# A change to a kernel

A Trainium2 kernel in raw Bass. Each change is traced through the code before it is run; then its result is given, and at the end why.

## The inputs

The reference program's inputs, by name, type and shape:

~~~text
x: float32 [32, 128, 128]
cond_1024: float32 [32, 128]
L0_cond_Wx: float32 [128, 512]
L0_cond_Wh: float32 [128, 512]
L0_cond_b: float32 [512]
L0_ffn_norm_weight: float32 [128]
L0_ffn_router_w: float32 [8, 128]
L0_ffn_sw1: float32 [128, 512]
L0_ffn_sb1: float32 [512]
L0_ffn_sw2: float32 [512, 128]
L0_ffn_sb2: float32 [128]
L0_ffn_ew1: float32 [8, 128, 512]
L0_ffn_eb1: float32 [8, 512]
L0_ffn_ew2: float32 [8, 512, 128]
L0_ffn_eb2: float32 [8, 128]
~~~

## The kernel

This version passes the check below. Parts that the changes do not touch are left out, as marked.

~~~python
import concourse.bass as bass
from concourse import mybir
from contextlib import ExitStack
F32 = mybir.dt.float32
F32R = mybir.dt.float32r
ALU = mybir.AluOpType
ACT = mybir.ActivationFunctionType
AX = mybir.AxisListType
N = 32
T = 128
D = 128
HID = 512
E = 8
X = E + 1
KT = HID // 128
GATES = 4
GS = 128 // N
STEPS = 16
TOK = STEPS * N
NG = STEPS // GS
CHUNKS = T // STEPS
TILES = X * KT
LEAD = 2
LAG = 3
ZB = 3
RING = 6
EPS_RMS = 1e-8
EPS_TOP = 1e-6
ROW_B1 = 0
ROW_B2 = ROW_B1 + TILES
ROW_NW = ROW_B2 + X
ROW_RW = ROW_NW + 1
ROW_H0 = ROW_RW + E
ROWS = ROW_H0 + N
def wait(eng, sem, value):
    if not isinstance(value, int) or value > 0:
        eng.wait_ge(sem, value)
def tiles_at(l):
    return range(TILES * (l - LEAD) // STEPS, TILES * (l - LEAD + 1) // STEPS)
class Segment:
    def __init__(self, ffn, lstm, base, first=False, last=False, tail=False, has_final=True):
        self.ffn, self.lstm, self.base = ffn, lstm, base
        self.first, self.last, self.tail = first, last, tail
# ... lines 44 to 48 left out
        for l in self.steps:
            if self.transposes_x(l):
                self.spare.append(("xt", l // GS + 1))
            if l == STEPS and not tail:
                self.spare.append(("stats", 0))
            if l == STEPS + 1 and not tail:
                self.spare.append(("scale", 0))
            if l == LEAD + 1 and has_final:
                self.spare.append(("final", 0))
            if l == LEAD + 1 and ffn is not None:
                self.spare.append(("comb", 0))
    def first_layer(self, l):
        if self.ffn is None:
            return []
        return list(range(LAG if l == LEAD else 0)) + [j + LAG for j in tiles_at(l) if j + LAG < TILES]
    def held_back(self, l):
        return self.first_layer(l)[-1:] if l >= LEAD else []
    def weighed_at(self, l):
        if self.ffn is None:
            return []
        return [j // KT - 1 for j in tiles_at(l) if j >= KT and j % KT == 1] + [X - 1] * (l == STEPS + LEAD - 1)
    def has_step(self, l):
        return not self.tail and not (self.last and l >= STEPS)
    def transposes_x(self, l):
        return not self.tail and l % GS == 0 and not (self.last and l // GS + 1 >= NG)
    def primes(self, l):
        return not self.tail and l % GS == 2 and not (self.last and l // GS + 1 >= NG)
    def use(self, name, k=0):
        return self.base + self.spare.index((name, k))
    def step(self, l):
        return self.lstm * STEPS + l
    def group(self, l):
        return self.lstm * NG + l // GS
def adaln_ffn_kernel(nc, x, cond, Wx, Wh, b, nw, rw, sw1, sb1, sw2, sb2, ew1, eb1, ew2, eb2, out):
    ctx = ExitStack()
    with ctx:
        def sb(name, shape, dt=F32):
            return ctx.enter_context(nc.sbuf_tensor(name, shape, dt))
        def ps(name):
            return ctx.enter_context(nc.psum_tensor(name, [128, 512], F32))
        def sem(name):
            return ctx.enter_context(nc.semaphore(name))
        x_group = [sb(f"x_group{s}", [128, D]) for s in range(2)]
        x_hi, x_lo = sb("x_hi", [D, 128], F32R), sb("x_lo", [D, 128], F32R)
        x_res = sb("x_res", [128, NG, D])
        out_sb = sb("out_sb", [128, NG, D])
        wx_raw, wh_raw = sb("wx_raw", [D, GATES * D]), sb("wh_raw", [D, GATES * D])
        wx, wh = sb("wx", [D, GATES * D]), sb("wh", [D, GATES * D])
        wx_hi, wx_lo = sb("wx_hi", [D, GATES * D], F32R), sb("wx_lo", [D, GATES * D], F32R)
        b_rows = sb("b_rows", [64, D])
        b_scale = sb("b_scale", [64, 1])
        b_scaled = sb("b_scaled", [64, D])
# ... lines 101 to 104 left out
        gates = [sb(f"gates{s}", [128, GATES + 1, N]) for s in range(2)]
        uv = sb("uv", [128, 2, N])
        tanh_c = sb("tanh_c", [128, N])
        hs = sb("hs", [128, (STEPS + LEAD) * N])
        h_sq = sb("h_sq", [128, TOK])
        params_in = sb("params_in", [ROWS, D])
        params = sb("params", [D, ROWS])
        h_init = sb("h_init", [128, N])
        nw_half = sb("nw_half", [128, 1])
        rw_half = sb("rw_half", [128, E])
        ident, ones = sb("ident", [128, 128]), sb("ones", [128, 1])
        before = sb("before", [128, E, E])
        minus_half = sb("minus_half", [128, NG])
        stats = sb("stats", [128, NG, 1 + E])
        var, rms = sb("var", [128, NG]), sb("rms", [128, NG])
        logits, probs = sb("logits", [128, NG, E]), sb("probs", [128, NG, E])
        above, equal = sb("above", [128, NG, E, E]), sb("equal", [128, NG, E, E])
# ... lines 122 to 125 left out
        comb_bc = sb("comb_bc", [128, E, TOK])
        xn = sb("xn", [128, TOK])
        xn_hi, xn_lo = sb("xn_hi", [128, TOK], F32R), sb("xn_lo", [128, TOK], F32R)
        w_raw = [sb(f"w_raw{x_}", [128, 2, HID]) for x_ in range(X)]
        w_hi = sb("w_hi", [128, X, 2, HID], F32R)
        w_lo = sb("w_lo", [128, X, 2, HID], F32R)
        h_full = [sb(f"h_full{s}", [128, TOK]) for s in range(RING)]
# ... lines 133 to 136 left out
        gate_ps = [ps(f"gate_ps{s}") for s in range(2)]
        z_ps = [ps(f"z_ps{s}") for s in range(ZB)]
        eo_ps = [ps(f"eo_ps{s}") for s in range(2)]
        spare_ps = ps("spare_ps")
# ... lines 141 to 144 left out
        s_wlstm = sem("lstm_weights_dma")
        s_brow = sem("b_rows_dma")
        s_w = [sem(f"w_dma{x_}") for x_ in range(X)]
        s_x_hi = sem("x_hi_done")
        s_x = [sem(f"x_group_dma{s}") for s in range(2)]
        s_res = sem("x_res_dma")
        s_out = sem("out_dma")
        s_setup = sem("setup_dve")
        s_wx = sem("wx_scaled")
        s_spare = sem("spare_written")
        s_spare_read = sem("spare_read")
        s_gates = sem("gates_summed")
        s_gates_act = sem("gates_tanh")
        s_uv = sem("uv_done")
        s_c = sem("cell_done")
        s_tanh_c = sem("tanh_c_done")
        s_h = sem("h_done")
        s_w_hi = sem("w_hi_done")
        s_w_split = sem("w_split_done")
        s_z = sem("z_done")
# ... lines 165 to 168 left out
        s_wt = sem("weighted_done")
        s_acc = sem("acc_done")
        s_sq = sem("h_sq_done")
        s_var = sem("var_done")
        s_rms = sem("rms_done")
        s_logits = sem("logits_done")
        s_probs = sem("probs_done")
# ... lines 176 to 180 left out
        s_row = sem("comb_rows_dma")
        s_bc = [sem(f"comb_bc_dma{s}") for s in range(2)]
        ROUTE = 7
        SETUP = 7
        block = ctx.enter_context(nc.Block())
        intro = Segment(None, 0, 0, first=True, has_final=False)
        early = Segment(0, 1, len(intro.spare), has_final=False)
        loop_base = early.base + len(early.spare)
        loop_uses = len(Segment(1, 2, 0).spare)
        LOOP_END = CHUNKS - 2
# ... lines 191 to 194 left out
        FINAL_USE = outro.base + len(outro.spare)
        def run(eng, segment):
            segment(intro)
            segment(early)
            with eng.Fori(1, LOOP_END) as i:
                segment(looped(i))
            segment(late)
            segment(outro)
        comb_dram = nc.dram_tensor("comb_scratch", (CHUNKS, E * TOK), F32, kind="Internal").ap()
# ... lines 204 to 207 left out
        def _(sp):
            def load_group(q, slot):
                for t in range(GS):
                    sp.dma_start(x_group[slot][t * N:(t + 1) * N, :], x_by_group[q, t]).then_inc(s_x[slot], 16)
# ... lines 212 to 222 left out
            load_group(0, 0)
            sp.dma_start(wx_raw[:, :], Wx).then_inc(s_wlstm, 16)
            sp.dma_start(wh_raw[:, :], Wh).then_inc(s_wlstm, 16)
            sp.wait_ge(s_zeroed, 1)
            for r in (0, 32):
                sp.dma_start(b_rows[r:r + GATES, :], b.rearrange("(g p) -> g p", p=128)).then_inc(s_brow, 16)
            load_group(1, 1)
            for n in range(X):
                w1, w2 = (sw1, sw2) if n == 0 else (ew1[n - 1], ew2[n - 1])
                sp.dma_start(w_raw[n][:, 0, :], w1).then_inc(s_w[n], 16)
                sp.dma_start(w_raw[n][:, 1, :].rearrange("p (j o) -> p j o", j=KT),
                             w2.rearrange("(j p) o -> p j o", p=128)).then_inc(s_w[n], 16)
            def segment(g):
                if g.first:
                    sp.wait_ge(s_spare, g.use("xt", 0) + 1)
                    load_group(2, 0)
                for l in g.steps:
                    if l == LEAD + 1 and g.ffn is not None:
                        if g.has_final:
                            sp.wait_ge(s_spare_read, g.use("final") + 1)
                            store(g.ffn - 1)
                        load_residual(g.ffn)
                        sp.wait_ge(s_spare_read, g.use("comb") + 1)
                        sp.dma_start(comb_dram[g.ffn].rearrange("(r t) -> r t", t=128), comb_rows[:, :]).then_inc(s_row, 16)
                        sp.wait_ge(s_row, (g.ffn + 1) * 16)
                        for half in range(2):
                            wait(sp, s_wt, g.ffn * X - (0 if half else E // 2))
                            sp.dma_start(comb_bc[:, half * E // 2:(half + 1) * E // 2, :].rearrange("p e t -> p (e t)"),
                                         comb_dram[g.ffn, half * E // 2 * TOK:(half + 1) * E // 2 * TOK].partition_broadcast(128)
                                         ).then_inc(s_bc[half], 16)
                    if g.transposes_x(l) and not g.last:
                        k = l // GS + 1
                        wait(sp, s_spare, g.use("xt", k) + 1)
                        load_group(g.group(l) + 3, k % 2)
            run(sp, segment)
            sp.wait_ge(s_spare_read, FINAL_USE + 1)
            store(CHUNKS - 1)
            sp.wait_ge(s_out, 16 * GS * CHUNKS)
        @block.gpsimd
        def _(pool):
            count = [0]
            def ordered(ins):
                count[0] += 1
                ins.then_inc(s_const_step, 1)
                pool.wait_ge(s_const_step, count[0])
# ... lines 268 to 284 left out
            pool.wait_ge(s_consts, 3)
            def squares(g, k):
                pool.wait_ge(s_h, g.step(GS * k + GS))
                cols = slice(k * 128, (k + 1) * 128)
                nc.gpsimd.tensor_tensor(h_sq[:, cols], hs[:, cols], hs[:, cols], ALU.mult).then_inc(s_sq, 1)
            def segment(g):
                for l in g.steps:
                    if not g.tail and l % GS == GS - 1 and l < STEPS:
                        squares(g, l // GS)
                    for n in g.weighed_at(l):
                            if n > 0:
                                pool.wait_ge(s_wt, g.ffn * X + n + 1)
                                wait(pool, s_acc, g.ffn * E + n - 1)
                                nc.gpsimd.tensor_tensor(acc[:, :], acc[:, :], weighted[n % 2][:, :], ALU.add).then_inc(s_acc, 1)
                    if not g.tail and l == STEPS:
                        pool.wait_ge(s_var, g.lstm + 1)
                        nc.gpsimd.tensor_tensor(rms[:, :], var[:, :], minus_half[:, :], ALU.pow).then_inc(s_rms, 1)
                        pool.wait_ge(s_rms, g.lstm + 1)
                        nc.gpsimd.tensor_tensor(logits[:, :, :], stats[:, :, 1:1 + E],
                                                rms[:, :].unsqueeze(2).broadcast_to([128, NG, E]), ALU.mult).then_inc(s_logits, 1)
                    if not g.tail and l == STEPS + 1:
                        pool.wait_ge(s_route, g.lstm * ROUTE + 2)
                        nc.gpsimd.tensor_tensor(equal[:, :, :, :], equal[:, :, :, :],
                                                before[:, :, :].unsqueeze(1).broadcast_to([128, NG, E, E]), ALU.mult).then_inc(s_masked, 1)
                        pool.wait_ge(s_masked, g.lstm * 2 + 1)
                        nc.gpsimd.tensor_tensor(above[:, :, :, :], above[:, :, :, :], equal[:, :, :, :], ALU.add).then_inc(s_masked, 1)
            run(pool, segment)
        @block.scalar
        def _(act):
            act.wait_ge(s_wlstm, 32)
            S = (GATES - 1) * D
            for dst in (wx, wx_hi):
                nc.scalar.mul(dst[:, 0:S], wx_raw[:, 0:S], 0.5)
                nc.scalar.mul(dst[:, S:], wx_raw[:, S:], 1.0)
            nc.scalar.mul(wh[:, 0:S], wh_raw[:, 0:S], 0.25)
            nc.scalar.mul(wh[:, S:], wh_raw[:, S:], 0.5).then_inc(s_wx, 1)
            def relu(g, j):
                J = g.ffn * TILES + j
                act.wait_ge(s_z, J + 1)
                wait(act, s_l2, J - RING + 1)
                bias = params[:, ROW_B1 + j:ROW_B1 + j + 1]
                if j % 2 == 0:
                    nc.scalar.activation(h_hi[j % RING][:, :], z_ps[j % ZB][:, :], ACT.Relu, bias=bias)
                nc.scalar.activation(h_full[j % RING][:, :], z_ps[j % ZB][:, :], ACT.Relu, bias=bias).then_inc(s_hf, 1)
            def segment(g):
                for l in g.steps:
                    if g.has_step(l):
                        s = g.step(l)
                        act.wait_ge(s_gates, s + 1)
                        nc.scalar.activation(gates[l % 2][:, 0:GATES, :],
                                             gate_ps[(l // GS) % 2][:, :].rearrange("p (g t n) -> p g t n", g=GATES, n=N)[:, :, l % GS, :],
                                             ACT.Tanh).then_inc(s_gates_act, 1)
                    for j in g.held_back(l - 1):
                        relu(g, j)
                    if g.has_step(l):
                        act.wait_ge(s_c, s + 1)
                        nc.scalar.activation(tanh_c[:, :], gates[(l + 1) % 2][:, GATES, :], ACT.Tanh, scale=0.5).then_inc(s_tanh_c, 1)
                    if g.first:
                        n, w = l // 2, l % 2
                        act.wait_ge(s_w[n], 32)
                        nc.scalar.copy(w_hi[:, n, w, :], w_raw[n][:, w, :]).then_inc(s_w_hi, 1)
                    for j in g.first_layer(l)[:-1]:
                        relu(g, j)
                    if not g.tail and l == STEPS:
                        act.wait_ge(s_logits, g.lstm + 1)
                        nc.scalar.activation(probs[:, :, :], logits[:, :, :], ACT.Sigmoid).then_inc(s_probs, 1)
            run(act, segment)
        @block.vector
        def _(dve):
            setup = [0]
            def ordered(ins):
                setup[0] += 1
                ins.then_inc(s_setup, 1)
                dve.wait_ge(s_setup, setup[0])
            dve.wait_ge(s_spare, intro.use("params") + 1)
            ordered(nc.vector.tensor_copy(params[:, :], spare_ps[:, 0:ROWS]))
            nc.vector.tensor_scalar(h_init[:, :], params[:, ROW_H0:ROW_H0 + N], 2.0, None, ALU.mult).then_inc(s_spare_read, 1)
            ordered(nc.vector.tensor_scalar(nw_half[:, :], params[:, ROW_NW:ROW_NW + 1], 0.5, None, ALU.mult))
            dve.wait_ge(s_spare, intro.use("xt", 0) + 1)
            ordered(nc.vector.tensor_copy(x_hi[:, :], spare_ps[:, 0:128]))
            nc.vector.tensor_tensor(x_lo[:, :], spare_ps[:, 0:128], x_hi[:, :].bitcast(F32), ALU.subtract).then_inc(s_spare_read, 1)
            dve.wait_ge(s_wx, 1)
            nc.vector.tensor_tensor(wx_lo[:, :], wx[:, :], wx_hi[:, :].bitcast(F32), ALU.subtract)
            dve.wait_ge(s_brow, 32)
            dve.wait_ge(s_consts, 3)
            ordered(nc.vector.tensor_scalar(b_scaled[:, :], b_rows[:, :], b_scale[:, 0:1], None, ALU.mult))
            ordered(nc.vector.tensor_copy(b_round[:, :], b_scaled[:, :]))
            nc.vector.tensor_copy(gate_maskr[:, :, :], gate_mask[:, :, :])
            nc.vector.tensor_copy(b_parts[0:32, :], b_scaled[0:32, :])
            ordered(nc.vector.tensor_tensor(b_parts[32:64, :], b_scaled[32:64, :], b_round[32:64, :].bitcast(F32), ALU.subtract))
            ordered(nc.vector.tensor_scalar(rw_half[:, :], params[:, ROW_RW:ROW_RW + E], nw_half[:, 0:1], None, ALU.mult))
            assert setup[0] == SETUP
            def split(g, j):
                J = g.ffn * TILES + j
                dve.wait_ge(s_hf, J + 1)
                if j % 2:
                    nc.vector.tensor_copy(h_hi[j % RING][:, :], h_full[j % RING][:, :]).then_inc(s_hi, 1)
                    dve.wait_ge(s_hi, g.ffn * (TILES // 2) + j // 2 + 1)
                nc.vector.tensor_tensor(h_lo[j % RING][:, :], h_full[j % RING][:, :],
                                        h_hi[j % RING][:, :].bitcast(F32), ALU.subtract).then_inc(s_lo, 1)
            def weigh(g, n):
                dve.wait_ge(s_l2, g.ffn * TILES + (n + 1) * KT)
                b2 = params[:, ROW_B2 + n:ROW_B2 + n + 1]
                if n == 0:
                    nc.vector.tensor_scalar(acc[:, :], eo_ps[0][:, :], b2, None, ALU.add).then_inc(s_wt, 1)
                else:
                    dve.wait_ge(s_bc[(n - 1) // (E // 2)], (g.ffn + 1) * 16)
                    wait(dve, s_acc, g.ffn * E + n - 2)
                    nc.vector.scalar_tensor_tensor(weighted[n % 2][:, :], eo_ps[n % 2][:, :], b2, comb_bc[:, n - 1, :],
                                                   ALU.add, ALU.mult).then_inc(s_wt, 1)
            def final(ffn, use):
                dve.wait_ge(s_spare, use + 1)
                dve.wait_ge(s_res, 16 * GS * (ffn + 1))
                wait(dve, s_out, 16 * GS * ffn)
                nc.vector.tensor_tensor(out_sb[:, :, :], spare_ps[:, :].rearrange("p (g d) -> p g d", g=NG),
                                        x_res[:, :, :], ALU.add).then_inc(s_spare_read, 1)
            def split_xn(g):
                c = g.lstm
                wait(dve, s_z, c * TILES)
                nc.vector.tensor_copy(xn_hi[:, :], xn[:, :]).then_inc(s_xhi, 1)
                dve.wait_ge(s_xhi, c + 1)
                nc.vector.tensor_tensor(xn_lo[:, :], xn[:, :], xn_hi[:, :].bitcast(F32), ALU.subtract).then_inc(s_xlo, 1)
            def compare(g):
                dve.wait_ge(s_probs, g.lstm + 1)
                other = probs[:, :, :].unsqueeze(2).broadcast_to([128, NG, E, E])
                own = probs[:, :, :].unsqueeze(3).broadcast_to([128, NG, E, E])
                nc.vector.tensor_tensor(above[:, :, :, :], other, own, ALU.is_gt).then_inc(s_route, 1)
                nc.vector.tensor_tensor(equal[:, :, :, :], other, own, ALU.is_equal).then_inc(s_route, 1)
            def choose(c):
                n = [2]
                def ordered(ins):
                    n[0] += 1
                    ins.then_inc(s_route, 1)
                    dve.wait_ge(s_route, c * ROUTE + n[0])
# ... lines 419 to 427 left out
            def segment(g):
                for l in g.steps:
                    if g.has_step(l):
                        s, now, nxt = g.step(l), gates[l % 2], gates[(l + 1) % 2]
                        dve.wait_ge(s_gates_act, s + 1)
                        wait(dve, s_c, s)
                        nc.vector.scalar_tensor_tensor(uv[:, :, :], now[:, 0:2, :], 1.0, now[:, 3:5, :], ALU.add, ALU.mult).then_inc(s_uv, 1)
                        dve.wait_ge(s_uv, s + 1)
                        nc.vector.scalar_tensor_tensor(nxt[:, GATES, :], uv[:, 1, :], 0.5, uv[:, 0, :], ALU.mult, ALU.add).then_inc(s_c, 1)
                    for j in g.held_back(l - 1):
                        split(g, j)
                    if g.has_step(l):
                        dve.wait_ge(s_tanh_c, s + 1)
                        nc.vector.scalar_tensor_tensor(hs[:, l * N:(l + 1) * N], now[:, 2, :], 1.0, tanh_c[:, :], ALU.add, ALU.mult).then_inc(s_h, 1)
                    if g.transposes_x(l):
                        wait(dve, s_spare, g.use("xt", l // GS + 1) + 1)
                        nc.vector.tensor_copy(x_hi[:, :], spare_ps[:, 0:128]).then_inc(s_x_hi, 1)
                        dve.wait_ge(s_x_hi, g.group(l) + 1)
                        nc.vector.tensor_tensor(x_lo[:, :], spare_ps[:, 0:128], x_hi[:, :].bitcast(F32), ALU.subtract).then_inc(s_spare_read, 1)
                    if not g.tail and l == STEPS:
                        dve.wait_ge(s_spare, g.use("stats") + 1)
                        nc.vector.tensor_copy(stats[:, :, :], spare_ps[:, 0:NG * (1 + E)].rearrange("p (g k) -> p g k", g=NG)).then_inc(s_spare_read, 1)
                        dve.wait_ge(s_spare_read, g.use("stats") + 1)
                        nc.vector.tensor_scalar(var[:, :], stats[:, :, 0], 1.0 / (4 * D), EPS_RMS, ALU.mult, ALU.add).then_inc(s_var, 1)
                    if not g.tail and l == STEPS + 1:
                        dve.wait_ge(s_spare, g.use("scale") + 1)
                        nc.vector.scalar_tensor_tensor(xn[:, :], hs[:, 0:TOK], nw_half[:, 0:1], spare_ps[:, :], ALU.mult, ALU.mult).then_inc(s_spare_read, 1)
                        dve.wait_ge(s_spare_read, g.use("scale") + 1)
                        if g.has_step(l):
                            nc.vector.tensor_copy(hs[:, 0:LEAD * N], hs[:, TOK:TOK + LEAD * N])
                    if l == LEAD + 1 and g.has_final:
                        final(g.ffn - 1, g.use("final"))
                    if g.first:
                        n, w = l // 2, l % 2
                        dve.wait_ge(s_w_hi, l + 1)
                        nc.vector.tensor_tensor(w_lo[:, n, w, :], w_raw[n][:, w, :], w_hi[:, n, w, :].bitcast(F32), ALU.subtract).then_inc(s_w_split, 1)
                    if not g.tail and l == STEPS + 1:
                        split_xn(g)
                    for j in g.first_layer(l)[:-1]:
                        split(g, j)
                    if l == LEAD and g.ffn is not None:
                        choose(g.ffn)
                    if l == LEAD + 1 and g.ffn is not None:
                        dve.wait_ge(s_spare, g.use("comb") + 1)
                        nc.vector.tensor_copy(comb_rows[:, :], spare_ps[0:E * NG, 0:128]).then_inc(s_spare_read, 1)
                    for n in g.weighed_at(l):
                        weigh(g, n)
                    if not g.tail and l == STEPS + 1:
                        compare(g)
            run(dve, segment)
            final(CHUNKS - 1, FINAL_USE)
        @block.tensor
        def _(pe):
            def to_spare(g_use):
                wait(pe, s_spare_read, g_use)
            def transpose_x(q_slot, q_use, waits):
                pe.wait_ge(s_x[q_slot], waits)
                to_spare(q_use)
                nc.tensor.transpose(spare_ps[:, 0:128], x_group[q_slot][:, :], ident[:, :]).then_inc(s_spare, 1)
            def prime(q_bank):
                bank = gate_ps[q_bank]
                nc.tensor.matmul(bank[:, :], b_parts[:, :], gate_maskr[:, :, :].rearrange("p g c -> p (g c)"), start=True, stop=False,
                                 skip_group_check=True)
                for k in range(GATES):
                    for w, moving in ((wx_hi, x_hi), (wx_lo, x_hi), (wx_hi, x_lo)):
                        nc.tensor.matmul(bank[:, k * 128:(k + 1) * 128], w[:, k * D:(k + 1) * D], moving[:, :], start=False, stop=False,
                                         skip_group_check=True)
            def lstm_step(g, l):
                s = g.step(l)
                if g.first and l == 0:
                    h = h_init[:, :]
                else:
                    wait(pe, s_h, s)
                    prev = l - 1 if (l > LEAD or g.first) else STEPS + LEAD - 1
                    h = hs[:, prev * N:(prev + 1) * N]
                bank = gate_ps[(l // GS) % 2]
                for k in range(GATES):
                    c0 = k * 128 + (l % GS) * N
                    last = nc.tensor.matmul(bank[:, c0:c0 + N], wh[:, k * D:(k + 1) * D], h, start=False, stop=(l % GS == GS - 1),
                                            skip_group_check=True)
                last.then_inc(s_gates, 1)
            def layer1(g, j):
                J = g.ffn * TILES + j
                n, k = j // KT, j % KT
                if j == 0:
                    pe.wait_ge(s_xlo, g.ffn + 1)
                wait(pe, s_hf, J - ZB + 1)
                if isinstance(g.ffn, int) and g.ffn == 0 and k == 0:
# ... lines 516 to 520 left out
            def layer2(g, j):
                J = g.ffn * TILES + j
# ... lines 523 to 532 left out
            def broadcast_columns(src):
                for k in range(NG):
                    last = nc.tensor.transpose(spare_ps[:, k * 128:(k + 1) * 128], src(k).broadcast_to([128, 128]), ident[:, :])
                last.then_inc(s_spare, 1)
            def final(ffn, use):
                pe.wait_ge(s_acc, E * (ffn + 1))
                to_spare(use)
                for k in range(NG):
                    last = nc.tensor.transpose(spare_ps[:, k * 128:(k + 1) * 128], acc[:, k * 128:(k + 1) * 128], ident[:, :])
                last.then_inc(s_spare, 1)
            def segment(g):
                if g.first:
                    pe.wait_ge(s_consts, 3)
                    pe.wait_ge(s_params_in, 7 * 16)
                    nc.tensor.transpose(spare_ps[:, 0:ROWS], params_in[:, :], ident[0:ROWS, 0:ROWS]).then_inc(s_spare, 1)
                    transpose_x(0, g.use("xt", 0), 16 * GS)
                    pe.wait_ge(s_setup, SETUP)
                    pe.wait_ge(s_wx, 1)
                    wait(pe, s_spare_read, g.use("xt", 0) + 1)
                    prime(0)
                for l in g.steps:
                    k = l // GS + 1
                    if g.has_step(l):
                        lstm_step(g, l)
                    if g.transposes_x(l):
                        transpose_x(k % 2, g.use("xt", k), (g.lstm * (NG // 2) + k // 2 + 1) * (16 * GS))
                    if g.primes(l):
                        if g.first or l > LEAD:
                            wait(pe, s_spare_read, g.use("xt", k) + 1)
                        prime(k % 2)
                    if not g.tail and l == STEPS:
                        pe.wait_ge(s_sq, NG * (g.lstm + 1))
                        to_spare(g.use("stats"))
                        for q in range(NG):
                            cols, c0 = slice(q * 128, (q + 1) * 128), q * (1 + E)
                            nc.tensor.matmul(spare_ps[:, c0:c0 + 1], h_sq[:, cols], ones[:, :], start=True, stop=True)
                            last = nc.tensor.matmul(spare_ps[:, c0 + 1:c0 + 1 + E], hs[:, cols], rw_half[:, :], start=True, stop=True)
                        last.then_inc(s_spare, 1)
                    if not g.tail and l == STEPS + 1:
                        pe.wait_ge(s_rms, g.lstm + 1)
                        to_spare(g.use("scale"))
                        broadcast_columns(lambda k: rms[:, k:k + 1])
                    if l == LEAD + 1 and g.has_final:
                        final(g.ffn - 1, g.use("final"))
                    if g.ffn is not None:
                        if l == LEAD:
                            for j in range(LAG):
                                layer1(g, j)
                        for j in tiles_at(l):
                            if j + LAG < TILES:
                                layer1(g, j + LAG)
                            layer2(g, j)
                    if l == LEAD + 1 and g.ffn is not None:
                        pe.wait_ge(s_comb, g.ffn + 1)
                        to_spare(g.use("comb"))
                        nc.tensor.transpose(spare_ps[0:E * NG, 0:128], comb[:, :, :].rearrange("p e g -> p (e g)"), ident[:, :]).then_inc(s_spare, 1)
            run(pe, segment)
            final(CHUNKS - 1, FINAL_USE)
_INS = ['x', 'cond_1024', 'L0_cond_Wx', 'L0_cond_Wh', 'L0_cond_b', 'L0_ffn_norm_weight', 'L0_ffn_router_w', 'L0_ffn_sw1',
        'L0_ffn_sb1', 'L0_ffn_sw2', 'L0_ffn_sb2', 'L0_ffn_ew1', 'L0_ffn_eb1', 'L0_ffn_ew2', 'L0_ffn_eb2']
_OUTS = [((N, T, D), 'float32')]
def kernel(**inputs):
# ... lines 595 to 600 left out
    for name in _INS:
        a = _np.ascontiguousarray(inputs[name])
        arrays[f"in_{name}_dram"] = a
        args.append(nc.dram_tensor(f"in_{name}_dram", a.shape, _mybir.dt.from_np(a.dtype), kind="ExternalInput").ap())
    for i, (shape, dtype) in enumerate(_OUTS):
        dt = _mybir.dt.from_np(_np.dtype(dtype))
        args.append(nc.dram_tensor(f"out_{i}_dram", shape, dt, kind="ExternalOutput").ap())
# ... lines 608 to 611 left out
~~~

## The check

Each version is built for the chip and then run in the instruction-level simulator with its race detector on. The run must end, and the outputs must be finite and agree with the reference within bounds. A version can fail by a data race, a semaphore race, a deadlock, NaN or inf, wrong values, a read of memory that it has not written, or a refusal by the build. The simulator fills memory that was never written with NaN and refuses most reads of bytes that still belong to an earlier tile. The race detector takes semaphore waits and drains, with what follows from them, as order. Queue order serves between TensorE's matmuls and transposes, except in the row-tile case below; on another engine it does not order a compute instruction's write after an earlier compute instruction's read, whatever the distance. It also counts as data races, when nothing orders them, two engines on one PSUM bank and 32-partition quadrant, reads included; two matmuls from different row tiles of one tiling mode into one bank and quadrant; and two Pool instructions in which different Q7 cores both read or both write the same 16 partitions, the cores being counted from each operand's start partition. A wait on an engine's compute instruction covers its earlier compute instructions. Most reads of SBUF or PSUM bytes last written under another tensor's name are refused, padding included.

## Change 1, to the kernel above

~~~diff
--- before.py
+++ after.py
@@ -3,6 +3,8 @@
 from contextlib import ExitStack
 F32 = mybir.dt.float32
 F32R = mybir.dt.float32r
+BF16 = mybir.dt.bfloat16
+F16 = mybir.dt.float16
 ALU = mybir.AluOpType
 ACT = mybir.ActivationFunctionType
 AX = mybir.AxisListType
@@ -20,10 +22,12 @@
 NG = STEPS // GS
 CHUNKS = T // STEPS
 TILES = X * KT
-LEAD = 2
+LEAD = 4
 LAG = 3
 ZB = 3
+WRING = 5
 RING = 6
+H_SCALE = 2.0 ** 12
 EPS_RMS = 1e-8
 EPS_TOP = 1e-6
 ROW_B1 = 0
@@ -49,9 +53,9 @@
         for l in self.steps:
             if self.transposes_x(l):
                 self.spare.append(("xt", l // GS + 1))
-            if l == STEPS and not tail:
+            if l == STEPS + 1 and not tail:
                 self.spare.append(("stats", 0))
-            if l == STEPS + 1 and not tail:
+            if l == STEPS + 2 and not tail:
                 self.spare.append(("scale", 0))
             if l == LEAD + 1 and has_final:
                 self.spare.append(("final", 0))
@@ -72,7 +76,7 @@
     def transposes_x(self, l):
         return not self.tail and l % GS == 0 and not (self.last and l // GS + 1 >= NG)
     def primes(self, l):
-        return not self.tail and l % GS == 2 and not (self.last and l // GS + 1 >= NG)
+        return self.transposes_x(l - 2)
     def use(self, name, k=0):
         return self.base + self.spare.index((name, k))
     def step(self, l):
@@ -89,12 +93,13 @@
         def sem(name):
             return ctx.enter_context(nc.semaphore(name))
         x_group = [sb(f"x_group{s}", [128, D]) for s in range(2)]
-        x_hi, x_lo = sb("x_hi", [D, 128], F32R), sb("x_lo", [D, 128], F32R)
+        x_t = sb("x_t", [D, 128])
         x_res = sb("x_res", [128, NG, D])
         out_sb = sb("out_sb", [128, NG, D])
         wx_raw, wh_raw = sb("wx_raw", [D, GATES * D]), sb("wh_raw", [D, GATES * D])
         wx, wh = sb("wx", [D, GATES * D]), sb("wh", [D, GATES * D])
-        wx_hi, wx_lo = sb("wx_hi", [D, GATES * D], F32R), sb("wx_lo", [D, GATES * D], F32R)
+        wh_parts = sb("wh_parts", [D, 3, GATES * D], BF16)
+        wh_rest = sb("wh_rest", [D, 2, GATES * D])
         b_rows = sb("b_rows", [64, D])
         b_scale = sb("b_scale", [64, 1])
         b_scaled = sb("b_scaled", [64, D])
@@ -105,17 +110,22 @@
         gates = [sb(f"gates{s}", [128, GATES + 1, N]) for s in range(2)]
         uv = sb("uv", [128, 2, N])
         tanh_c = sb("tanh_c", [128, N])
+        o_scaled = sb("o_scaled", [128, N])
         hs = sb("hs", [128, (STEPS + LEAD) * N])
+        h_a, h_b = sb("h_a", [128, (STEPS + LEAD) * N], F16), sb("h_b", [128, (STEPS + LEAD) * N], F16)
+        rw_parts = sb("rw_parts", [128, 3, E], BF16)
+        rw_rest = sb("rw_rest", [128, 2, E])
         h_sq = sb("h_sq", [128, TOK])
         params_in = sb("params_in", [ROWS, D])
         params = sb("params", [D, ROWS])
         h_init = sb("h_init", [128, N])
-        nw_half = sb("nw_half", [128, 1])
-        rw_half = sb("rw_half", [128, E])
+        nw_scaled = sb("nw_scaled", [128, 1])
+        rw_scaled = sb("rw_scaled", [128, E])
         ident, ones = sb("ident", [128, 128]), sb("ones", [128, 1])
         before = sb("before", [128, E, E])
         minus_half = sb("minus_half", [128, NG])
-        stats = sb("stats", [128, NG, 1 + E])
+        stats = sb("stats", [128, NG, 1 + 3 * E])
+        raw_logits = sb("raw_logits", [128, NG, E])
         var, rms = sb("var", [128, NG]), sb("rms", [128, NG])
         logits, probs = sb("logits", [128, NG, E]), sb("probs", [128, NG, E])
         above, equal = sb("above", [128, NG, E, E]), sb("equal", [128, NG, E, E])
@@ -126,7 +136,7 @@
         comb_bc = sb("comb_bc", [128, E, TOK])
         xn = sb("xn", [128, TOK])
         xn_hi, xn_lo = sb("xn_hi", [128, TOK], F32R), sb("xn_lo", [128, TOK], F32R)
-        w_raw = [sb(f"w_raw{x_}", [128, 2, HID]) for x_ in range(X)]
+        w_raw = [sb(f"w_raw{x_}", [128, 2, HID]) for x_ in range(WRING)]
         w_hi = sb("w_hi", [128, X, 2, HID], F32R)
         w_lo = sb("w_lo", [128, X, 2, HID], F32R)
         h_full = [sb(f"h_full{s}", [128, TOK]) for s in range(RING)]
@@ -145,7 +155,6 @@
         s_wlstm = sem("lstm_weights_dma")
         s_brow = sem("b_rows_dma")
         s_w = [sem(f"w_dma{x_}") for x_ in range(X)]
-        s_x_hi = sem("x_hi_done")
         s_x = [sem(f"x_group_dma{s}") for s in range(2)]
         s_res = sem("x_res_dma")
         s_out = sem("out_dma")
@@ -158,6 +167,9 @@
         s_uv = sem("uv_done")
         s_c = sem("cell_done")
         s_tanh_c = sem("tanh_c_done")
+        s_o = sem("o_scaled_done")
+        s_hs = sem("hs_done")
+        s_wh = sem("wh_split")
         s_h = sem("h_done")
         s_w_hi = sem("w_hi_done")
         s_w_split = sem("w_split_done")
@@ -169,6 +181,7 @@
         s_wt = sem("weighted_done")
         s_acc = sem("acc_done")
         s_sq = sem("h_sq_done")
+        s_raw = sem("raw_logits_done")
         s_var = sem("var_done")
         s_rms = sem("rms_done")
         s_logits = sem("logits_done")
@@ -181,7 +194,8 @@
         s_row = sem("comb_rows_dma")
         s_bc = [sem(f"comb_bc_dma{s}") for s in range(2)]
         ROUTE = 7
-        SETUP = 7
+        SETUP = 6
+        SPLIT3 = 5
         block = ctx.enter_context(nc.Block())
         intro = Segment(None, 0, 0, first=True, has_final=False)
         early = Segment(0, 1, len(intro.spare), has_final=False)
@@ -227,11 +241,13 @@
             for r in (0, 32):
                 sp.dma_start(b_rows[r:r + GATES, :], b.rearrange("(g p) -> g p", p=128)).then_inc(s_brow, 16)
             load_group(1, 1)
-            for n in range(X):
+            def load_expert(n):
                 w1, w2 = (sw1, sw2) if n == 0 else (ew1[n - 1], ew2[n - 1])
-                sp.dma_start(w_raw[n][:, 0, :], w1).then_inc(s_w[n], 16)
-                sp.dma_start(w_raw[n][:, 1, :].rearrange("p (j o) -> p j o", j=KT),
+                sp.dma_start(w_raw[n % WRING][:, 0, :], w1).then_inc(s_w[n], 16)
+                sp.dma_start(w_raw[n % WRING][:, 1, :].rearrange("p (j o) -> p j o", j=KT),
                              w2.rearrange("(j p) o -> p j o", p=128)).then_inc(s_w[n], 16)
+            for n in range(WRING):
+                load_expert(n)
             def segment(g):
                 if g.first:
                     sp.wait_ge(s_spare, g.use("xt", 0) + 1)
@@ -250,6 +266,10 @@
                             sp.dma_start(comb_bc[:, half * E // 2:(half + 1) * E // 2, :].rearrange("p e t -> p (e t)"),
                                          comb_dram[g.ffn, half * E // 2 * TOK:(half + 1) * E // 2 * TOK].partition_broadcast(128)
                                          ).then_inc(s_bc[half], 16)
+                    n = WRING + l // 2 - 1
+                    if g.first and l % 2 == 0 and WRING <= n < X:
+                        sp.wait_ge(s_w_split, 2 * (n - WRING + 1))
+                        load_expert(n)
                     if g.transposes_x(l) and not g.last:
                         k = l // GS + 1
                         wait(sp, s_spare, g.use("xt", k) + 1)
@@ -296,13 +316,14 @@
                                 pool.wait_ge(s_wt, g.ffn * X + n + 1)
                                 wait(pool, s_acc, g.ffn * E + n - 1)
                                 nc.gpsimd.tensor_tensor(acc[:, :], acc[:, :], weighted[n % 2][:, :], ALU.add).then_inc(s_acc, 1)
-                    if not g.tail and l == STEPS:
+                    if not g.tail and l == STEPS + 1:
                         pool.wait_ge(s_var, g.lstm + 1)
                         nc.gpsimd.tensor_tensor(rms[:, :], var[:, :], minus_half[:, :], ALU.pow).then_inc(s_rms, 1)
                         pool.wait_ge(s_rms, g.lstm + 1)
-                        nc.gpsimd.tensor_tensor(logits[:, :, :], stats[:, :, 1:1 + E],
+                        pool.wait_ge(s_raw, g.lstm + 1)
+                        nc.gpsimd.tensor_tensor(logits[:, :, :], raw_logits[:, :, :],
                                                 rms[:, :].unsqueeze(2).broadcast_to([128, NG, E]), ALU.mult).then_inc(s_logits, 1)
-                    if not g.tail and l == STEPS + 1:
+                    if not g.tail and l == STEPS + 2:
                         pool.wait_ge(s_route, g.lstm * ROUTE + 2)
                         nc.gpsimd.tensor_tensor(equal[:, :, :, :], equal[:, :, :, :],
                                                 before[:, :, :].unsqueeze(1).broadcast_to([128, NG, E, E]), ALU.mult).then_inc(s_masked, 1)
@@ -313,11 +334,10 @@
         def _(act):
             act.wait_ge(s_wlstm, 32)
             S = (GATES - 1) * D
-            for dst in (wx, wx_hi):
-                nc.scalar.mul(dst[:, 0:S], wx_raw[:, 0:S], 0.5)
-                nc.scalar.mul(dst[:, S:], wx_raw[:, S:], 1.0)
-            nc.scalar.mul(wh[:, 0:S], wh_raw[:, 0:S], 0.25)
-            nc.scalar.mul(wh[:, S:], wh_raw[:, S:], 0.5).then_inc(s_wx, 1)
+            nc.scalar.mul(wx[:, 0:S], wx_raw[:, 0:S], 0.5)
+            nc.scalar.mul(wx[:, S:], wx_raw[:, S:], 1.0)
+            nc.scalar.mul(wh[:, 0:S], wh_raw[:, 0:S], 0.5 / H_SCALE)
+            nc.scalar.mul(wh[:, S:], wh_raw[:, S:], 1.0 / H_SCALE).then_inc(s_wx, 1)
             def relu(g, j):
                 J = g.ffn * TILES + j
                 act.wait_ge(s_z, J + 1)
@@ -339,13 +359,13 @@
                     if g.has_step(l):
                         act.wait_ge(s_c, s + 1)
                         nc.scalar.activation(tanh_c[:, :], gates[(l + 1) % 2][:, GATES, :], ACT.Tanh, scale=0.5).then_inc(s_tanh_c, 1)
-                    if g.first:
+                    if g.first and l < 2 * X:
                         n, w = l // 2, l % 2
                         act.wait_ge(s_w[n], 32)
-                        nc.scalar.copy(w_hi[:, n, w, :], w_raw[n][:, w, :]).then_inc(s_w_hi, 1)
+                        nc.scalar.copy(w_hi[:, n, w, :], w_raw[n % WRING][:, w, :]).then_inc(s_w_hi, 1)
                     for j in g.first_layer(l)[:-1]:
                         relu(g, j)
-                    if not g.tail and l == STEPS:
+                    if not g.tail and l == STEPS + 2:
                         act.wait_ge(s_logits, g.lstm + 1)
                         nc.scalar.activation(probs[:, :, :], logits[:, :, :], ACT.Sigmoid).then_inc(s_probs, 1)
             run(act, segment)
@@ -358,13 +378,10 @@
                 dve.wait_ge(s_setup, setup[0])
             dve.wait_ge(s_spare, intro.use("params") + 1)
             ordered(nc.vector.tensor_copy(params[:, :], spare_ps[:, 0:ROWS]))
-            nc.vector.tensor_scalar(h_init[:, :], params[:, ROW_H0:ROW_H0 + N], 2.0, None, ALU.mult).then_inc(s_spare_read, 1)
-            ordered(nc.vector.tensor_scalar(nw_half[:, :], params[:, ROW_NW:ROW_NW + 1], 0.5, None, ALU.mult))
+            nc.vector.tensor_scalar(h_init[:, :], params[:, ROW_H0:ROW_H0 + N], H_SCALE, None, ALU.mult).then_inc(s_spare_read, 1)
+            ordered(nc.vector.tensor_scalar(nw_scaled[:, :], params[:, ROW_NW:ROW_NW + 1], 1.0 / H_SCALE, None, ALU.mult))
             dve.wait_ge(s_spare, intro.use("xt", 0) + 1)
-            ordered(nc.vector.tensor_copy(x_hi[:, :], spare_ps[:, 0:128]))
-            nc.vector.tensor_tensor(x_lo[:, :], spare_ps[:, 0:128], x_hi[:, :].bitcast(F32), ALU.subtract).then_inc(s_spare_read, 1)
-            dve.wait_ge(s_wx, 1)
-            nc.vector.tensor_tensor(wx_lo[:, :], wx[:, :], wx_hi[:, :].bitcast(F32), ALU.subtract)
+            nc.vector.tensor_copy(x_t[:, :], spare_ps[:, 0:128]).then_inc(s_spare_read, 1)
             dve.wait_ge(s_brow, 32)
             dve.wait_ge(s_consts, 3)
             ordered(nc.vector.tensor_scalar(b_scaled[:, :], b_rows[:, :], b_scale[:, 0:1], None, ALU.mult))
@@ -372,8 +389,23 @@
             nc.vector.tensor_copy(gate_maskr[:, :, :], gate_mask[:, :, :])
             nc.vector.tensor_copy(b_parts[0:32, :], b_scaled[0:32, :])
             ordered(nc.vector.tensor_tensor(b_parts[32:64, :], b_scaled[32:64, :], b_round[32:64, :].bitcast(F32), ALU.subtract))
-            ordered(nc.vector.tensor_scalar(rw_half[:, :], params[:, ROW_RW:ROW_RW + E], nw_half[:, 0:1], None, ALU.mult))
+            ordered(nc.vector.tensor_scalar(rw_scaled[:, :], params[:, ROW_RW:ROW_RW + E], nw_scaled[:, 0:1], None, ALU.mult))
             assert setup[0] == SETUP
+            n = [0]
+            def split3(parts, rest, whole):
+                def step(ins):
+                    n[0] += 1
+                    ins.then_inc(s_wh, 1)
+                    dve.wait_ge(s_wh, n[0])
+                step(nc.vector.tensor_copy(parts[:, 0, :], whole))
+                step(nc.vector.tensor_tensor(rest[:, 0, :], whole, parts[:, 0, :], ALU.subtract))
+                step(nc.vector.tensor_copy(parts[:, 1, :], rest[:, 0, :]))
+                step(nc.vector.tensor_tensor(rest[:, 1, :], rest[:, 0, :], parts[:, 1, :], ALU.subtract))
+                step(nc.vector.tensor_copy(parts[:, 2, :], rest[:, 1, :]))
+            dve.wait_ge(s_wx, 1)
+            split3(wh_parts, wh_rest, wh[:, :])
+            split3(rw_parts, rw_rest, rw_scaled[:, :])
+            assert n[0] == 2 * SPLIT3
             def split(g, j):
                 J = g.ffn * TILES + j
                 dve.wait_ge(s_hf, J + 1)
@@ -400,6 +432,7 @@
                                         x_res[:, :, :], ALU.add).then_inc(s_spare_read, 1)
             def split_xn(g):
                 c = g.lstm
+                dve.wait_ge(s_spare_read, g.use("scale") + 1)
                 wait(dve, s_z, c * TILES)
                 nc.vector.tensor_copy(xn_hi[:, :], xn[:, :]).then_inc(s_xhi, 1)
                 dve.wait_ge(s_xhi, c + 1)
@@ -434,34 +467,40 @@
                         nc.vector.scalar_tensor_tensor(uv[:, :, :], now[:, 0:2, :], 1.0, now[:, 3:5, :], ALU.add, ALU.mult).then_inc(s_uv, 1)
                         dve.wait_ge(s_uv, s + 1)
                         nc.vector.scalar_tensor_tensor(nxt[:, GATES, :], uv[:, 1, :], 0.5, uv[:, 0, :], ALU.mult, ALU.add).then_inc(s_c, 1)
+                        nc.vector.tensor_scalar(o_scaled[:, :], now[:, 2, :], 1.0, H_SCALE / 2, ALU.add, ALU.mult).then_inc(s_o, 1)
                     for j in g.held_back(l - 1):
                         split(g, j)
                     if g.has_step(l):
                         dve.wait_ge(s_tanh_c, s + 1)
-                        nc.vector.scalar_tensor_tensor(hs[:, l * N:(l + 1) * N], now[:, 2, :], 1.0, tanh_c[:, :], ALU.add, ALU.mult).then_inc(s_h, 1)
+                        dve.wait_ge(s_o, s + 1)
+                        cols = slice(l * N, (l + 1) * N)
+                        nc.vector.tensor_tensor(h_a[:, cols], o_scaled[:, :], tanh_c[:, :], ALU.mult)
+                        nc.vector.tensor_tensor(hs[:, cols], o_scaled[:, :], tanh_c[:, :], ALU.mult).then_inc(s_hs, 1)
+                        dve.wait_ge(s_hs, s + 1)
+                        nc.vector.tensor_tensor(h_b[:, cols], hs[:, cols], h_a[:, cols], ALU.subtract).then_inc(s_h, 1)
                     if g.transposes_x(l):
                         wait(dve, s_spare, g.use("xt", l // GS + 1) + 1)
-                        nc.vector.tensor_copy(x_hi[:, :], spare_ps[:, 0:128]).then_inc(s_x_hi, 1)
-                        dve.wait_ge(s_x_hi, g.group(l) + 1)
-                        nc.vector.tensor_tensor(x_lo[:, :], spare_ps[:, 0:128], x_hi[:, :].bitcast(F32), ALU.subtract).then_inc(s_spare_read, 1)
-                    if not g.tail and l == STEPS:
+                        nc.vector.tensor_copy(x_t[:, :], spare_ps[:, 0:128]).then_inc(s_spare_read, 1)
+                    if not g.tail and l == STEPS + 1:
                         dve.wait_ge(s_spare, g.use("stats") + 1)
-                        nc.vector.tensor_copy(stats[:, :, :], spare_ps[:, 0:NG * (1 + E)].rearrange("p (g k) -> p g k", g=NG)).then_inc(s_spare_read, 1)
+                        nc.vector.tensor_copy(stats[:, :, :], spare_ps[:, 0:NG * (1 + 3 * E)].rearrange("p (g k) -> p g k", g=NG)).then_inc(s_spare_read, 1)
                         dve.wait_ge(s_spare_read, g.use("stats") + 1)
-                        nc.vector.tensor_scalar(var[:, :], stats[:, :, 0], 1.0 / (4 * D), EPS_RMS, ALU.mult, ALU.add).then_inc(s_var, 1)
-                    if not g.tail and l == STEPS + 1:
+                        nc.vector.tensor_scalar(var[:, :], stats[:, :, 0], 1.0 / (D * H_SCALE * H_SCALE), EPS_RMS, ALU.mult, ALU.add).then_inc(s_var, 1)
+                        nc.vector.tensor_reduce(raw_logits[:, :, :], stats[:, :, 1:].rearrange("p g (k e) -> p g e k", k=3),
+                                                AX.X, ALU.add).then_inc(s_raw, 1)
+                    if not g.tail and l == STEPS + 2:
                         dve.wait_ge(s_spare, g.use("scale") + 1)
-                        nc.vector.scalar_tensor_tensor(xn[:, :], hs[:, 0:TOK], nw_half[:, 0:1], spare_ps[:, :], ALU.mult, ALU.mult).then_inc(s_spare_read, 1)
-                        dve.wait_ge(s_spare_read, g.use("scale") + 1)
-                        if g.has_step(l):
-                            nc.vector.tensor_copy(hs[:, 0:LEAD * N], hs[:, TOK:TOK + LEAD * N])
+                        nc.vector.scalar_tensor_tensor(xn[:, :], hs[:, 0:TOK], nw_scaled[:, 0:1], spare_ps[:, :], ALU.mult, ALU.mult).then_inc(s_spare_read, 1)
+                    if l == STEPS + LEAD - 1 and g.has_step(l):
+                        for state in (hs, h_a, h_b):
+                            nc.vector.tensor_copy(state[:, 0:LEAD * N], state[:, TOK:TOK + LEAD * N])
                     if l == LEAD + 1 and g.has_final:
                         final(g.ffn - 1, g.use("final"))
-                    if g.first:
+                    if g.first and l < 2 * X:
                         n, w = l // 2, l % 2
                         dve.wait_ge(s_w_hi, l + 1)
-                        nc.vector.tensor_tensor(w_lo[:, n, w, :], w_raw[n][:, w, :], w_hi[:, n, w, :].bitcast(F32), ALU.subtract).then_inc(s_w_split, 1)
-                    if not g.tail and l == STEPS + 1:
+                        nc.vector.tensor_tensor(w_lo[:, n, w, :], w_raw[n % WRING][:, w, :], w_hi[:, n, w, :].bitcast(F32), ALU.subtract).then_inc(s_w_split, 1)
+                    if not g.tail and l == STEPS + 3:
                         split_xn(g)
                     for j in g.first_layer(l)[:-1]:
                         split(g, j)
@@ -472,7 +511,7 @@
                         nc.vector.tensor_copy(comb_rows[:, :], spare_ps[0:E * NG, 0:128]).then_inc(s_spare_read, 1)
                     for n in g.weighed_at(l):
                         weigh(g, n)
-                    if not g.tail and l == STEPS + 1:
+                    if not g.tail and l == STEPS + 2:
                         compare(g)
             run(dve, segment)
             final(CHUNKS - 1, FINAL_USE)
@@ -489,22 +528,28 @@
                 nc.tensor.matmul(bank[:, :], b_parts[:, :], gate_maskr[:, :, :].rearrange("p g c -> p (g c)"), start=True, stop=False,
                                  skip_group_check=True)
                 for k in range(GATES):
-                    for w, moving in ((wx_hi, x_hi), (wx_lo, x_hi), (wx_hi, x_lo)):
-                        nc.tensor.matmul(bank[:, k * 128:(k + 1) * 128], w[:, k * D:(k + 1) * D], moving[:, :], start=False, stop=False,
-                                         skip_group_check=True)
+                    nc.tensor.matmul(bank[:, k * 128:(k + 1) * 128], wx[:, k * D:(k + 1) * D], x_t[:, :], start=False, stop=False,
+                                     skip_group_check=True)
             def lstm_step(g, l):
                 s = g.step(l)
+                bank = gate_ps[(l // GS) % 2]
                 if g.first and l == 0:
-                    h = h_init[:, :]
-                else:
-                    wait(pe, s_h, s)
-                    prev = l - 1 if (l > LEAD or g.first) else STEPS + LEAD - 1
-                    h = hs[:, prev * N:(prev + 1) * N]
-                bank = gate_ps[(l // GS) % 2]
+                    for k in range(GATES):
+                        c0 = k * 128
+                        last = nc.tensor.matmul(bank[:, c0:c0 + N], wh[:, k * D:(k + 1) * D], h_init[:, :], start=False, stop=False,
+                                                skip_group_check=True)
+                    last.then_inc(s_gates, 1)
+                    return
+                wait(pe, s_h, s)
+                if g.first and l == 1:
+                    pe.wait_ge(s_wh, SPLIT3)
+                prev = l - 1 if (l > LEAD or g.first) else STEPS + LEAD - 1
+                cols = slice(prev * N, (prev + 1) * N)
                 for k in range(GATES):
                     c0 = k * 128 + (l % GS) * N
-                    last = nc.tensor.matmul(bank[:, c0:c0 + N], wh[:, k * D:(k + 1) * D], h, start=False, stop=(l % GS == GS - 1),
-                                            skip_group_check=True)
+                    for w, h in ((0, h_a), (1, h_a), (2, h_a), (0, h_b), (1, h_b)):
+                        last = nc.tensor.matmul(bank[:, c0:c0 + N], wh_parts[:, w, k * D:(k + 1) * D], h[:, cols], start=False,
+                                                stop=(l % GS == GS - 1), skip_group_check=True)
                 last.then_inc(s_gates, 1)
             def layer1(g, j):
                 J = g.ffn * TILES + j
@@ -557,18 +602,21 @@
                     if g.transposes_x(l):
                         transpose_x(k % 2, g.use("xt", k), (g.lstm * (NG // 2) + k // 2 + 1) * (16 * GS))
                     if g.primes(l):
-                        if g.first or l > LEAD:
-                            wait(pe, s_spare_read, g.use("xt", k) + 1)
+                        wait(pe, s_spare_read, g.use("xt", k) + 1)
                         prime(k % 2)
-                    if not g.tail and l == STEPS:
+                    if not g.tail and l == STEPS + 1:
                         pe.wait_ge(s_sq, NG * (g.lstm + 1))
+                        if g.first:
+                            pe.wait_ge(s_wh, 2 * SPLIT3)
                         to_spare(g.use("stats"))
                         for q in range(NG):
-                            cols, c0 = slice(q * 128, (q + 1) * 128), q * (1 + E)
+                            cols, c0 = slice(q * 128, (q + 1) * 128), q * (1 + 3 * E)
                             nc.tensor.matmul(spare_ps[:, c0:c0 + 1], h_sq[:, cols], ones[:, :], start=True, stop=True)
-                            last = nc.tensor.matmul(spare_ps[:, c0 + 1:c0 + 1 + E], hs[:, cols], rw_half[:, :], start=True, stop=True)
+                            parts = rw_parts[:, :, :].rearrange("p k e -> p (k e)")
+                            nc.tensor.matmul(spare_ps[:, c0 + 1:c0 + 1 + 3 * E], h_a[:, cols], parts, start=True, stop=False)
+                            last = nc.tensor.matmul(spare_ps[:, c0 + 1:c0 + 1 + 3 * E], h_b[:, cols], parts, start=False, stop=True)
                         last.then_inc(s_spare, 1)
-                    if not g.tail and l == STEPS + 1:
+                    if not g.tail and l == STEPS + 2:
                         pe.wait_ge(s_rms, g.lstm + 1)
                         to_spare(g.use("scale"))
                         broadcast_columns(lambda k: rms[:, k:k + 1])
~~~

### Trace

1. The diff, in order.
 - Constants: BF16 and F16, LEAD 2 to 4, WRING 5, H_SCALE.
 - Segment: stats moves to STEPS+1, scale to STEPS+2, and `primes(l)` becomes `transposes_x(l - 2)`.
 - Buffers: x_t replaces x_hi/x_lo; wh_parts, wh_rest, o_scaled, h_a, h_b, rw_parts, rw_rest and raw_logits are new; stats is wider; w_raw has 5 slots.
 - Semaphores: s_x_hi goes; s_o, s_hs, s_wh and s_raw come. SETUP is 6, SPLIT3 is 5.
 - SP: `load_expert` through the ring.
 - Pool: rms/logits at l=17, mask at l=18.
 - ACT: rescaled weights, w_raw ring, sigmoid at l=18.
 - DVE: `split3`, o_scaled, h_a/hs/h_b, x_t copy, stats/reduce, scale, state copy at l=19, split_xn at 19, compare at 18.
 - PE: one fp32 product per gate in prime, five products per gate in the step, stats with rw_parts, later stats and scale.

2. Range of l. The line defining `self.steps` is left out. `prev = l - 1 if (l > LEAD or g.first) else STEPS + LEAD - 1` makes the first l of a non-first segment LEAD. `step(l)` is lstm*16+l, and the gate semaphores must advance once per step. So intro runs 0..19 (steps 0..19) and early runs 4..19 (steps 20..35). A non-first segment running l=3 would repeat step lstm*16+3, which the previous segment already ran as its l=19.

3. Do primes fit LEAD=4? Intro transposes at 0,4,8,12,16 and primes at 2,6,10,14,18. At 18, k=5 gives bank 1, and early's l=4 uses bank (4//4)%2=1. Early primes at 6,10,14,18. Each prime waits for the x_t copy by `wait(pe, s_spare_read, g.use("xt", k) + 1)`. The next x_t write waits for a transpose queued behind the previous prime, so both directions are ordered.

4. Setup. `ordered` is called for params, nw_scaled, b_scaled, b_round, b_parts and rw_scaled: 6, matching SETUP. Two split3 calls give 10 on s_wh, each step waited. PE reads wh_parts from l=1 behind s_wh≥5, and rw_parts at l=17 behind s_wh≥10. At l=0 it reads fp32 wh after s_wx. Each new buffer is written before it is read.

5. Ring of experts. At l=2,4,6,8, n=5,6,7,8, waiting for s_w_split 2,4,6,8. Expert 5 reuses slot 0; count 2 means both halves of expert 0 are subtracted, and those subtractions waited for ACT's copies. `l < 2 * X` limits the splits to 18, so n stays at most 8. The last load waits for 8 splits, which DVE reaches at l=7 without needing expert 8.

6. Recurrence on DVE. o_scaled is followed by s_o≥s+1 before use. h_a and hs are followed by s_hs≥s+1, and that wait also covers the earlier h_a. h_b then increments s_h, which PE awaits. The next o_scaled write follows the s_hs wait, which covers its readers. ACT rewrites tanh_c only after s_c of the next step, also later. Magnitude: |h| stays within 4096, inside fp16. Operands are SBUF, and one-byte or PSUM write rules are not touched.

7. State copy at l=19. Before the change, the copy followed a wait on a later DVE instruction. Now h_b for columns 608:640 is written with `.then_inc(s_h, 1)`, and DVE does not await s_h before copying `h_b[:, 512:640]`. The hs and h_a copies stand between and carry no waits; those two sources are covered by s_hs. Is the h_b read ordered? The Trainium skill says the DRAIN after every DVE op does not make a same-engine read-after-write safe, and reports that one intervening DVE op removed the stale read. Two intervene here. The check names write-after-read as the unordered case at any distance; a read after a write at this distance is left open. This remains a possible race in intro. The overwritten columns 0:128 are safe: the xn read at l=18 is covered by the step-19 uv wait, and the PE stats reads precede s_spare.

8. Stats and space. Columns are 4*25=100, inside one bank. The h_a product starts and the h_b product accumulates immediately after; a later q's start clears bits, not data. raw_logits is rewritten only after compare of the previous chunk, which follows Pool's read through s_logits and s_probs. Four w_raw buffers go (16 KiB per partition) together with wx_hi/wx_lo and x_hi/x_lo; wh_parts (3072 bytes), wh_rest (4096) and h_a/h_b (2560) are the main additions, so space shrinks.

9. Squares on Pool, an unedited line affected by LEAD: `if not g.tail and l % GS == GS - 1 and l < STEPS: squares(g, l // GS)`. How often does it run? Intro, l in 0..19: l=3,7,11,15, so s_sq reaches 4. Early, l in 4..19: l=7,11,15 only. l=3 is outside the range, and l=19 fails `l < STEPS`. s_sq reaches 7. With LEAD=2 the range 2..17 held 3,7,11,15, giving four.

10. Who needs the fourth? At l=17, PE executes `pe.wait_ge(s_sq, NG * (g.lstm + 1))`: 4 in intro, met; 8 in early, with 7 available. The only printed increment is in `squares`; the left-out Pool lines precede the segments and do not belong to this per-chunk work. Could Pool move on and supply it from the next segment? Before it can move on, Pool has to pass `pool.wait_ge(s_var, g.lstm + 1)` in early at l=17, needing 2. DVE increments s_var only after `dve.wait_ge(s_spare, g.use("stats") + 1)`, and that increment comes from PE behind the s_sq wait. The cycle is PE on Pool, Pool on DVE, DVE on PE.

11. Are later stages consistent? Scale at 18, compare at 18 after ACT's sigmoid at 18, mask at Pool's 18, and split_xn at 19 all follow their producers. By l=18 the last layer-1 tiles 34 and 35 are issued, so the s_z wait in split_xn at 19 can be met. No other stall appears before early's l=17.

12. Weighing. The hang in early at l=17 is certain on every schedule: three square groups where four are awaited. The h_b copy in intro comes earlier, but whether the detector objects depends on how it treats a DVE read two instructions after the write. The certain fault leads, so a deadlock is forecast, with a data race as the alternative.

Verdict before the run: it deadlocks (chance of passing: 3 in 100).

### Result

The version failed with a data race.

~~~text
RaceCondition: Single-core race (core 0)
READ(h_b) without proper synchronization with prior op WRITE(h_b) which is DVE instruction #169, but this READ is only synchronized with DVE instructions through #168.
Prior Instruction I-1898 : DVE TensorTensor wait:S[hs_done]>=20 out=[dt.float16@h_b_set+608:[[640, 128], [1, 32]]] in=[dt.float32@hs_set+608:[[640, 128], [1, 32]], dt.float16@h_a_set+608:[[640, 128], [1, 32]]] op=AluOpType.subtract  update:S[h_done]++1
Current Instruction I-1901 : DVE TensorCopy out=[dt.float16@h_b_set:[[640, 128], [1, 128]]] in=[dt.float16@h_b_set+512:[[640, 128], [1, 128]]] 
~~~

## Trying a fix

Step 7 names this read: I-1901 copies h_b from column 512, but DVE order reaches only #168, not #169, I-1898. A wait on s_h before the copies closes it. Steps 9 and 10's missing fourth squares must return at l == LEAD, waiting past the moved copy of hs.

~~~diff
--- before.py
+++ after.py
@@ -305,9 +305,11 @@
             pool.wait_ge(s_consts, 3)
             def squares(g, k):
-                pool.wait_ge(s_h, g.step(GS * k + GS))
+                pool.wait_ge(s_h, g.step(max(GS * k + GS, LEAD + 1)))
                 cols = slice(k * 128, (k + 1) * 128)
                 nc.gpsimd.tensor_tensor(h_sq[:, cols], hs[:, cols], hs[:, cols], ALU.mult).then_inc(s_sq, 1)
             def segment(g):
                 for l in g.steps:
+                    if not g.tail and not g.first and l == LEAD:
+                        squares(g, 0)
                     if not g.tail and l % GS == GS - 1 and l < STEPS:
                         squares(g, l // GS)
@@ -493,4 +495,5 @@
                         nc.vector.scalar_tensor_tensor(xn[:, :], hs[:, 0:TOK], nw_scaled[:, 0:1], spare_ps[:, :], ALU.mult, ALU.mult).then_inc(s_spare_read, 1)
                     if l == STEPS + LEAD - 1 and g.has_step(l):
+                        dve.wait_ge(s_h, g.step(l) + 1)
                         for state in (hs, h_a, h_b):
                             nc.vector.tensor_copy(state[:, 0:LEAD * N], state[:, TOK:TOK + LEAD * N])
~~~

The s_h wait covers I-1898. Every chunk now gives four s_sq increments. In early, squares 0 waits for s_h of 21, whose increment follows the DVE copy; the old bound, 20, came before it. Bounds for k of 1 to 3 stay at 8, 12 and 16, so the last chunk's 16 steps suffice. The risks are a fault in left-out lines or later chunks that never ran, and the value bounds; a pass is likelier than not. Chance of passing: 82 in 100.

The patched version passed the check.

The run confirms that the patched version ends without a race and with good values; it was not run on a chip. The `s_h` wait cures the reported fault. The squares hunks were not tested alone, and no run showed the hang they target. They order more than is needed in intro: `squares(g, 0)` waits for `LEAD + 1` steps there too, though nothing is copied before it. No other printed place needs mending.

## Why change 1 failed

The deciding rule comes from the check: waits and drains, with what follows from them, make order, and among compute instructions queue order serves only between TensorE's matmuls and transposes, except in the row-tile case. The message applies it to a DVE pair.

The passing kernel had no `h_b`. Its `hs` copy followed `dve.wait_ge(s_spare_read, g.use("scale") + 1)`, met by a DVE instruction later than the `hs` write, so that write was covered.

On a chip, the Trainium skill's Vector engine page reports stale same-engine reads, and says one intervening DVE op removes them. The `hs` and `h_a` copies intervene, so harm from this pair is unlikely; not run. The page also says AWS's compiler wants a semaphore for such a read.

The trace in hindsight. Step 7 found the exact pair but called it "left open", arguing from intervening instructions, a chip measurement. The check accepts waits and drains, and reserves queue order for TensorE, so two unwaited copies order nothing. The write-after-read sentence it leaned on grants no exemption for reads after writes. Step 12 repeated the error: "whether the detector objects depends on how it treats a DVE read two instructions after the write". The read is the third instruction after the write, with two between. The race was certain, and it lies in intro, ahead of early's l=17, so the forecast that put the deadlock first was wrong.

The hang in steps 9 and 10 holds by the printed code and the range that step 2 infers for `self.steps`, whose line is left out, though no run shows it: early squares only at 7, 11 and 15, giving 7 where PE wants 8. The patched version lacks it, since `squares(g, 0)` at `l == LEAD` supplies the fourth. Restoring the call alone would leave a gap that the trace did not see: the `hs` copy at l=19 follows that step's `s_h` increment, so the old bound of 20 does not cover it, and the bound of 21 does. The other counts recheck: 6 setup steps, 10 splits, 4 ring loads.

To carry over. Off TensorE, when a new instruction is added after the one whose semaphore the engine last awaited, check that a same-engine reader behind it waits on the new instruction or on a later compute instruction of that engine, follows an explicit drain, or is ordered behind it by what follows from other waits and drains. Under this check, intervening Vector instructions do not replace that wait.
